# A change to a kernel

A Trainium2 kernel in raw Bass. Each change is traced through the code before it is run; then its result is given, and at the end why.

## The inputs

The reference program's inputs, by name, type and shape:

~~~text
L0_attn_X: float32 [8, 256, 128]
L0_attn_ln1_w: float32 [2, 128]
L0_attn_ln1_b: float32 [2, 128]
L0_attn_ln2_w: float32 [2, 128]
L0_attn_ln2_b: float32 [2, 128]
L0_attn_WQ: float32 [2, 8, 128, 16]
L0_attn_WK: float32 [2, 8, 128, 16]
L0_attn_WV: float32 [2, 8, 128, 16]
L0_attn_gn_w: float32 [2, 128]
L0_attn_gn_b: float32 [2, 128]
L0_attn_WG: float32 [2, 128, 128]
L0_attn_WO: float32 [2, 128, 128]
L0_attn_ffn_w1: float32 [2, 128, 512]
L0_attn_ffn_b1: float32 [2, 512]
L0_attn_ffn_w2: float32 [2, 512, 128]
L0_attn_ffn_b2: float32 [2, 128]
L0_ffn_w_gate: int32 [384, 128]
L0_ffn_w_up: int32 [384, 128]
L0_ffn_w_down: int32 [128, 384]
~~~

## The kernel

This version passes the check below. Parts that the changes do not touch are left out, as marked.

~~~python
from contextlib import ExitStack
import numpy as np
import concourse.bass as bass
from concourse import mybir
F32 = mybir.dt.float32
I32 = mybir.dt.int32
ALU = mybir.AluOpType
ACT = mybir.ActivationFunctionType
AX_X = mybir.AxisListType.X
P = 128
B, S, D = 8, 256, 128
L, H = 2, 8
HD = D // H
FFN = 512
HID = 384
T = S // P
G = 4
NF = FFN // P
NS = HID // P
# ... lines 20 to 52 left out
def retention_kernel(nc, x, ln1_w, ln1_b, ln2_w, ln2_b, WQ, WK, WV, gn_w, gn_b, WG, WO,
# ... lines 54 to 56 left out
    with ctx:
        def sb(name, shape, dt=F32):
            return ctx.enter_context(nc.sbuf_tensor(name, shape, dt))
        def sem(name):
            return ctx.enter_context(nc.semaphore(name))
        def sem2(name):
            return [sem(f"{name}{s}") for s in range(L)]
        xall = sb("xall", [P, B * T, D])
# ... lines 65 to 70 left out
        w1 = [sb(f"w1_{s}", [P, FFN]) for s in range(L)]
        w2 = [sb(f"w2_{s}", [P, NF, D]) for s in range(L)]
        b2 = [sb(f"b2_{s}", [P, D]) for s in range(L)]
        gw = [sb(f"gw{s}", [T * H, D]) for s in range(L)]
        gspread = [sb(f"gspread{s}", [T * H, T, D]) for s in range(L)]
# ... lines 76 to 79 left out
        eps = sb("eps", [P, T])
        qint = [sb(f"qint{k}", [P, NS, P], I32) for k in range(3)]
        qflt = [sb(f"qflt{k}", [P, NS, P]) for k in range(3)]
        sw = [sb(f"sw{k}", [P, NS, P]) for k in range(3)]
        xn = sb("xn", [P, T, D])
        x1 = sb("x1", [P, T, D])
        lin = [xn, x1]
        resid = [sb(f"resid{s}", [P, T, D]) for s in range(L)]
        nst = L * 2 + 1
        st = [sb(f"st{k}", [P, T, 6]) for k in range(nst)]
        mv = [sb(f"mv{k}", [P, T, 2]) for k in range(nst)]
        ve = [sb(f"ve{k}", [P, T]) for k in range(nst)]
        rs = [sb(f"rs{k}", [P, T]) for k in range(nst)]
        nrm = [sb(f"nrm{s}", [P, T, D]) for s in range(L)]
        xT = [sb(f"xT{s}", [P, S]) for s in range(L)]
        rcos = [sb(f"rcos{s}", [P, T, 2 * D]) for s in range(L)]
        rsin = [sb(f"rsin{s}", [P, T, 2 * D]) for s in range(L)]
        qk = [sb(f"qk{s}", [P, T, 2 * D]) for s in range(L)]
        vpad = [sb(f"vpad{s}", [P, T, G, 4, HD]) for s in range(L)]
        gT = [sb(f"gT{s}", [P, S]) for s in range(L)]
        qT = [sb(f"qT{s}", [P, S]) for s in range(L)]
        kT = [sb(f"kT{s}", [P, 2, S]) for s in range(L)]
# ... lines 102 to 110 left out
        yres = [sb(f"yres{s}", [P, T, D]) for s in range(L)]
        yb = [sb(f"yb{s}", [P, T, D]) for s in range(L)]
        ybx = sb("ybx", [P, T, D])
        nrm2 = [sb(f"nrm2_{s}", [P, T, D]) for s in range(L)]
        y2T = [sb(f"y2T{s}", [P, S]) for s in range(L)]
        hT = [sb(f"hT{s}", [P, NF, S]) for s in range(L)]
        snT = sb("snT", [P, S])
        sg = sb("sg", [P, NS, S])
        sh = sb("sh", [P, NS, S])
        osb = sb("osb", [P, T, D])
        SC = ctx.enter_context(nc.psum_tensor("SC", [P, G, 512], F32))
        A = [ctx.enter_context(nc.psum_tensor(f"A{s}", [P, 512], F32)) for s in range(L)]
        F = [ctx.enter_context(nc.psum_tensor(f"F{k}", [P, 512], F32)) for k in range(2)]
        ld_x, ld_msk, ld_vec, ld_rot, ld_spr, ld_q = (sem(n) for n in ("ld_x", "ld_msk", "ld_vec", "ld_rot", "ld_spr", "ld_q"))
        ld_qkv, ld_wg, ld_wo, ld_w1, ld_w2, ld_b2, ld_gw = (
            sem2(n) for n in ("ld_qkv", "ld_wg", "ld_wo", "ld_w1", "ld_w2", "ld_b2", "ld_gw"))
        vec_turned, vec_ready, half_ready, pad_ready, qflt_ready, sw_turned, sw_ready = (
            sem(n) for n in ("vec_turned", "vec_ready", "half_ready", "pad_ready", "qflt_ready", "sw_turned", "sw_ready"))
        wv_sum, wv_mean, wv_ready, gspread_ready = (
            sem2(n) for n in ("wv_sum", "wv_mean", "wv_ready", "gspread_ready"))
        ln_stats, ln_mv, ln_eps, ln_rstd, ln_done = (
# ... lines 132 to 143 stand in the diff
        ffn1_done = [[sem(f"ffn1_done{s}_{k}") for k in range(2)] for s in range(L)]
        h_ready = [[sem(f"h_ready{s}_{k}") for k in range(2)] for s in range(L)]
        s_turned, snT_ready, down_done, side_ready, ybx_ready, stored = (
            sem(n) for n in ("s_turned", "snT_ready", "down_done", "side_ready", "ybx_ready", "stored"))
        gu_done = [sem(f"gu_done{k}") for k in range(NS)]
        sg_ready = [sem(f"sg_ready{k}") for k in range(NS)]
        sh_ready = [sem(f"sh_ready{k}") for k in range(NS)]
        def on(j):
            return not isinstance(j, int) or 0 <= j < B
        def wait(eng, s, value):
            if isinstance(value, int):
                if value > 0:
                    eng.wait_ge(s, value)
            else:
                eng.wait_ge(s, value)
        def passed(eng, s, j):
            wait(eng, s, j + 1)
        def bank_free(eng, *users):
            for s, j in users:
                if on(j):
                    passed(eng, s, j)
                    return
        def run(eng, iteration):
# ... lines 167 to 170 left out
            for i in range(B - 1, N_ITER):
# ... lines 172 to 174 left out
        vp_flat = [vpad[s][:, :, :, :, :].rearrange("p t g a k -> p t g (a k)") for s in range(L)]
        def v_heads(s, t):
# ... lines 177 to 182 stand in the diff
            x_v = x.rearrange("b (t p) d -> p (b t) d", p=P)
            sp.dma_start(xall[:, 0:T, :], x_v[:, 0:T, :]).then_inc(ld_x, 16)
# ... lines 185 to 187 left out
            sp.dma_start(vrow[B1:B1 + L * NF, :], ffn_b1.rearrange("l (n p) -> (l n) p", p=P)).then_inc(ld_vec, 16)
# ... lines 189 to 199 left out
            def iteration(i):
                j = i - 3
                if on(j):
                    passed(sp, x1_ready[1], j)
                    sp.dma_start(o_v[:, bass.ds(j * T, T), :], osb[:, :, :]).then_inc(stored, 16)
            run(sp, iteration)
            sp.wait_ge(stored, 16 * B)
        @block.scalar
        def _(act):
            act.dma_start(wg[0][:, :], WG[0]).then_inc(ld_wg[0], 16)
            act.dma_start(wo[0][:, :], WO[0]).then_inc(ld_wo[0], 16)
            act.dma_start(xall[:, T:, :], x.rearrange("b (t p) d -> p (b t) d", p=P)[:, T:, :]).then_inc(ld_x, 16)
            act.dma_start(spr[:, :, :], spread.rearrange("p (t d) -> p t d", t=T)).then_inc(ld_spr, 16)
            for s in range(L):
                act.dma_start(w1[s][:, :], ffn_w1[s]).then_inc(ld_w1[s], 16)
                act.dma_start(w2[s][:, :, :], ffn_w2[s].rearrange("(n p) d -> p n d", p=P)).then_inc(ld_w2[s], 16)
# ... lines 216 to 218 left out
            def x_affine(s, j):
                passed(act, x_turned[s], j)
                wait(act, g_done[s], j)
                nc.scalar.activation(xT[s][:, :], A[s][:, 0:S], ACT.Identity, bias=col(LN1B + s),
                                     scale=col(LN1W + s)).then_inc(xT_ready[s], 1)
            def gate(s, j):
                passed(act, g_done[s], j)
                wait(act, z_ready[s], j)
                nc.scalar.activation(gT[s][:, :], A[s][:, 0:S], ACT.Silu).then_inc(g_ready[s], 1)
            def values(s, j):
                passed(act, rot_parts[s], j)
                wait(act, y_done[s], j)
                for t in range(T):
                    v = nc.scalar.activation(v_heads(s, t), SC[:, 2 * s + t, 2 * D:3 * D].rearrange(
                        "p (g a k) -> p g a k", g=G, a=2), ACT.Copy)
                v.then_inc(v_ready[s], 1)
            def qk_evacuate(s, j):
                passed(act, qk_turned[s], j)
                wait(act, y_done[s], j)
# ... lines 238 to 241 left out
                k.then_inc(qkT_ready[s], 1)
            def y_evacuate(s, j):
                passed(act, y_done[s], j)
                wait(act, ys_ready[s], j)
                nc.scalar.activation(yT[s][:, :], A[s][:, 0:S], ACT.Copy).then_inc(yT_ready[s], 1)
                wait(act, gvar_done[s], j)
                nc.scalar.activation(ysq[s][:, :], A[s][:, 0:S], ACT.Square).then_inc(ysq_ready[s], 1)
            def y_affine(s, j):
                passed(act, y_turned[s], j)
                wait(act, ffn1_done[s][1], j)
                nc.scalar.activation(y2T[s][:, :], F[s][:, 0:S], ACT.Identity, bias=col(LN2B + s),
                                     scale=col(LN2W + s)).then_inc(y2T_ready[s], 1)
            def ffn_silu(s, k, j):
                wait(act, ffn2_done[s], j)
# ... lines 256 to 262 stand in the diff
                passed(act, s_turned, j)
                wait(act, gu_done[NS - 1], j)
                nc.scalar.activation(snT[:, :], F[1][:, 0:S], ACT.Copy).then_inc(snT_ready, 1)
            def side_silu(k, j):
                passed(act, gu_done[k], j)
                wait(act, sh_ready[k], j)
                nc.scalar.activation(sg[:, k, :], F[SIDE_BANK[k]][:, 0:S], ACT.Silu).then_inc(sg_ready[k], 1)
            def iteration(i):
# ... lines 271 to 311 stand in the diff
        @block.gpsimd
        def _(pool):
# ... lines 314 to 319 left out
            def ln_root(k, j):
                passed(pool, ln_mv[k], j)
                nc.gpsimd.tensor_tensor(ve[k][:, :], mv[k][:, :, 1], eps[:, :], ALU.add).then_inc(ln_eps[k], 1)
                passed(pool, ln_eps[k], j)
                wait(pool, ln_done[k], j)
                nc.gpsimd.tensor_tensor(rs[k][:, :], ve[k][:, :], half[:, 0:T], ALU.pow).then_inc(ln_rstd[k], 1)
            def rotate_sum(s, j):
                passed(pool, rot_parts[s], j)
                wait(pool, state_done[s], j)
                nc.gpsimd.tensor_tensor(qk[s][:, :, :], rcos[s][:, :, :], rsin[s][:, :, :], ALU.add).then_inc(qk_ready[s], 1)
            def group_root(s, j):
                passed(pool, gvar_ready[s], j)
                wait(pool, grstd_turned[s], j)
                nc.gpsimd.tensor_tensor(grs[s][:, :], gve[s][:, :], half[:, :], ALU.pow).then_inc(grstd_ready[s], 1)
            def residual_plus_bias(s, j):
                passed(pool, yres_ready[s], j)
                wait(pool, x1_ready[s], j)
                nc.gpsimd.tensor_tensor(yb[s][:, :, :], yres[s][:, :, :],
                                        b2[s][:, :].unsqueeze(1).broadcast_to([P, T, D]), ALU.add).then_inc(yb_ready[s], 1)
                if s == L - 1:
                    passed(pool, yb_ready[s], j)
                    passed(pool, side_ready, j)
                    nc.gpsimd.tensor_tensor(ybx[:, :, :], yb[s][:, :, :], xall[:, bass.ds(j * T, T), :],
                                            ALU.add).then_inc(ybx_ready, 1)
            def iteration(i):
                j0, j1, j2, j3 = i, i - 1, i - 2, i - 3
                if on(j0):
                    rotate_sum(0, j0)
# ... lines 348 to 367 stand in the diff
            pool.wait_ge(ld_b2[1], 16)
            ln_root(0, 0)
            ln_root(1, 0)
            run(pool, iteration)
        @block.vector
        def _(dve):
            def ln_statistics(k, src, j):
                wait(dve, ln_eps[k], j)
                if not isinstance(j, int):
                    passed(dve, ld_x, j)
                for t in range(T):
                    b = nc.vector.bn_stats(st[k][:, t, :], src(t))
                b.then_inc(ln_stats[k], 1)
                dve.wait_ge(ld_x, 32)
                passed(dve, ln_stats[k], j)
                for t in range(T):
                    b = nc.vector.bn_aggr(mv[k][:, t, :], st[k][:, t, :])
                b.then_inc(ln_mv[k], 1)
            def ln_normalise(k, dst, src, j):
                passed(dve, ln_rstd[k], j)
                for t in range(T):
                    b = nc.vector.tensor_scalar(dst[:, t, :], src(t), mv[k][:, t, 0:1], rs[k][:, t:t + 1],
                                                ALU.subtract, ALU.mult)
                b.then_inc(ln_done[k], 1)
            def x_tile(j):
                return lambda t: xall[:, bass.ds(j * T + t, 1), :].rearrange("p a d -> p (a d)")
            def tile_of(buf):
                return lambda t: buf[:, t, :]
            def input_stats(j):
                ln_statistics(0, x_tile(j), j)
            def input_norm(j):
                if not (isinstance(j, int) and j == 0):
                    passed(dve, s_turned, j - 1)
                    passed(dve, resid_ready[0], j - 1)
                ln_normalise(0, xn, x_tile(j), j)
            def ln1_stats(s, j):
                passed(dve, [ln_done[0], x1_ready[0]][s], j)
                ln_statistics(1 + s, tile_of(lin[s]), j)
            def ln1_norm(s, j):
                wait(dve, x_turned[s], j)
                ln_normalise(1 + s, nrm[s], tile_of(lin[s]), j)
            def keep_residual(s, j):
                passed(dve, ln_done[1 + s], j)
                wait(dve, yres_ready[s], j)
                nc.vector.tensor_copy(resid[s][:, :, :], lin[s][:, :, :]).then_inc(resid_ready[s], 1)
            def rotate(s, j):
                passed(dve, qkv_done[s], j)
                wait(dve, qk_ready[s], j)
                q = SC[:, 2 * s:2 * s + 2, 0:2 * D]
                nc.vector.tensor_tensor(rcos[s][:, :, :], q, rot[:, 0, :, :], ALU.mult)
                for t in range(T):
                    pairs = SC[:, 2 * s + t, 0:2 * D].rearrange("p (n a) -> p n a", a=2)[:, :, ::-1]
                    r = nc.vector.tensor_tensor(rsin[s][:, t, :].rearrange("p (n a) -> p n a", a=2), pairs,
                                                rot[:, 1, t, :].rearrange("p (n a) -> p n a", a=2), ALU.mult)
                r.then_inc(rot_parts[s], 1)
            def mask_state(s, j):
                passed(dve, state_done[s], j)
# ... lines 425 to 437 stand in the diff
                nc.vector.tensor_scalar(gve[s][:, :], A[s][:, 0:T * H], EPS, None, ALU.add).then_inc(gvar_ready[s], 1)
            def group_rstd(s, j):
                passed(dve, grstd_turned[s], j)
                wait(dve, grstd_spread[s], j)
                nc.vector.tensor_copy(grT[s][:, :], A[s][0:T * H, 0:P]).then_inc(grstdT_ready[s], 1)
            def gate_y(s, j):
                passed(dve, grstd_spread[s], j)
                passed(dve, yT_ready[s], j)
                nc.vector.tensor_tensor(ys[s][:, :], A[s][:, 0:S], yT[s][:, :], ALU.mult).then_inc(ys_ready[s], 1)
                passed(dve, ys_ready[s], j)
                passed(dve, g_ready[s], j)
                wait(dve, o_done[s], j)
                nc.vector.scalar_tensor_tensor(out=zT[s][:, :], in0=ys[s][:, :], scalar=col(GNB + s), in1=gT[s][:, :],
                                               op0=ALU.add, op1=ALU.mult).then_inc(z_ready[s], 1)
            def add_residual(s, j):
                passed(dve, o_done[s], j)
                passed(dve, resid_ready[s], j)
                wait(dve, yb_ready[s], j)
                nc.vector.tensor_tensor(yres[s][:, :, :], A[s][:, 0:S].rearrange("p (t d) -> p t d", t=T),
                                        resid[s][:, :, :], ALU.add).then_inc(yres_ready[s], 1)
            def ln2_stats(s, j):
                passed(dve, yres_ready[s], j)
                ln_statistics(3 + s, tile_of(yres[s]), j)
            def ln2_norm(s, j):
                wait(dve, y_turned[s], j)
                ln_normalise(3 + s, nrm2[s], tile_of(yres[s]), j)
            def layer0_out(j):
# ... lines 465 to 478 stand in the diff
                wait(dve, down_done, j)
# ... lines 480 to 486 stand in the diff
                for k in range(3):
                    q = nc.vector.tensor_scalar(qflt[k][:, :, :], qint[k][:, :, :], QSCALE, None, ALU.mult)
                q.then_inc(qflt_ready, 1)
            def side_weights_out():
                dve.wait_ge(sw_turned, 1)
                for k in range(2):
                    nc.vector.tensor_copy(sw[k][:, :, :], SC[:, 2 + k, 0:NS * P].rearrange("p (n q) -> p n q", n=NS))
                nc.vector.tensor_copy(sw[2][:, :, :], F[0][:, 0:NS * P].rearrange("p (n q) -> p n q", n=NS)).then_inc(sw_ready, 1)
            def centre_values(s):
                dve.wait_ge(ld_qkv[s], 48)
                nc.vector.tensor_reduce(vmean[s][:, :], wqkv[s][:, 2, :, :], AX_X, ALU.add).then_inc(wv_sum[s], 1)
# ... lines 498 to 500 left out
                nc.vector.tensor_tensor(wqkv[s][:, 2, :, :], wqkv[s][:, 2, :, :],
                                        vmean[s][:, :].unsqueeze(2).broadcast_to([P, H, HD]), ALU.add).then_inc(wv_ready[s], 1)
            def spread_weights(s):
                dve.wait_ge(ld_gw[s], 16)
                nc.vector.tensor_tensor(gspread[s][:, :, :], spr[:, :, :],
                                        gw[s][:, :].unsqueeze(1).broadcast_to([T * H, T, D]), ALU.mult).then_inc(gspread_ready[s], 1)
            def iteration(i):
                j0, j1, j2, j3 = i, i - 1, i - 2, i - 3
                if on(j1):
                    ln2_norm(0, j1)
                if on(j0):
# ... lines 512 to 567 stand in the diff
            nc.vector.tensor_copy(vcol[:, :], A[0][:, 0:NVEC]).then_inc(vec_ready, 1)
            input_norm(0)
            ln1_stats(0, 0)
            ln1_norm(0, 0)
# ... lines 572 to 580 left out
        def _(pe):
            mm = nc.tensor.matmul
            def x_turn(s, j):
                passed(pe, ln_done[1 + s], j)
                bank_free(pe, (yres_ready[s], j - 1))
                for t in range(T):
                    m = nc.tensor.transpose(A[s][:, t * P:(t + 1) * P], nrm[s][:, t, :], ident)
# ... lines 588 to 595 stand in the diff
                m.then_inc(qkv_done[s], 1)
                mm(A[s][:, 0:S], wg[s][:, :], xT[s][:, :], start=True, stop=True).then_inc(g_done[s], 1)
            def qk_turn(s, j):
                passed(pe, qk_ready[s], j)
                passed(pe, g_ready[s], j)
                for c in range(2):
                    for t in range(T):
# ... lines 603 to 627 stand in the diff
                        for g in range(G):
                            head = vp_flat[s][:, t, g, 32 * r:32 * r + 32]
                            mm(A[s][32 * g:32 * g + 32, t * P:(t + 1) * P], head, sc[s][:, g, r * T + t, :],
                               start=(r == 0 and t == 0), stop=(r == 1 and t == 0), skip_group_check=True)
                mm(A[s][:, P:2 * P], stm[s][:, :], qT[s][:, P:2 * P], start=False, stop=True,
                   skip_group_check=True).then_inc(y_done[s], 1)
            def variance(s, j):
                passed(pe, ysq_ready[s], j)
                for t in range(T):
                    m = mm(A[s][:, t * H:(t + 1) * H], ysq[s][:, t * P:(t + 1) * P], msk[:, HEADMEAN:HEADMEAN + H],
                           start=True, stop=True)
                m.then_inc(gvar_done[s], 1)
# ... lines 640 to 647 left out
            def project_out(s, j):
                passed(pe, z_ready[s], j)
                for t in range(T):
                    m = mm(A[s][:, t * P:(t + 1) * P], zT[s][:, t * P:(t + 1) * P], wo[s][:, :], start=True, stop=True)
                m.then_inc(o_done[s], 1)
            def y_turn(s, j):
                passed(pe, ln_done[3 + s], j)
                for t in range(T):
                    m = nc.tensor.transpose(F[s][:, t * P:(t + 1) * P], nrm2[s][:, t, :], ident)
                m.then_inc(y_turned[s], 1)
# ... lines 658 to 673 stand in the diff
                    m = nc.tensor.transpose(F[1][:, t * P:(t + 1) * P], xn[:, t, :], ident)
                m.then_inc(s_turned, 1)
            def side_in(k, j):
                passed(pe, snT_ready, j)
                b = F[SIDE_BANK[k]]
                mm(b[:, 0:S], sw[0][:, k, :], snT[:, :], start=True, stop=True)
                mm(b[:, S:2 * S], sw[1][:, k, :], snT[:, :], start=True, stop=True).then_inc(gu_done[k], 1)
            def side_down(j):
                for k in range(NS):
# ... lines 683 to 689 stand in the diff
                pe.wait_ge(qflt_ready, 1)
                for k in range(3):
                    b = [SC[:, 2, :], SC[:, 3, :], F[0][:, :]][k]
# ... lines 693 to 696 left out
            def iteration(i):
# ... lines 698 to 774 stand in the diff
            pe.wait_ge(vec_ready, 1)
# ... lines 776 to 799 left out
~~~

## The check

Each version is built for the chip and then run in the instruction-level simulator with its race detector on. The run must end, and the outputs must be finite and agree with the reference within bounds. A version can fail by a data race, a semaphore race, a deadlock, NaN or inf, wrong values, a read of memory that it has not written, or a refusal by the build. The simulator fills memory that was never written with NaN and refuses most reads of bytes that still belong to an earlier tile. The race detector takes semaphore waits and drains, with what follows from them, as order. Queue order serves between TensorE's matmuls and transposes, except in the row-tile case below; on another engine it does not order a compute instruction's write after an earlier compute instruction's read, whatever the distance. It also counts as data races, when nothing orders them, two engines on one PSUM bank and 32-partition quadrant, reads included; two matmuls from different row tiles of one tiling mode into one bank and quadrant; and two Pool instructions in which different Q7 cores both read or both write the same 16 partitions, the cores being counted from each operand's start partition. A wait on an engine's compute instruction covers its earlier compute instructions. Most reads of SBUF or PSUM bytes last written under another tensor's name are refused, padding included.

## Change 1, to the kernel above

~~~diff
--- before.py
+++ after.py
@@ -132,12 +132,12 @@
             [sem(f"{n}{k}") for k in range(nst)] for n in ("ln_stats", "ln_mv", "ln_eps", "ln_rstd", "ln_done"))
         x_turned, xT_ready, qkv_done, g_done, rot_parts, qk_ready, v_ready, g_ready = (
             sem2(n) for n in ("x_turned", "xT_ready", "qkv_done", "g_done", "rot_parts", "qk_ready", "v_ready", "g_ready"))
-        qk_turned, qkT_ready, state_done, scores_done, state_ready, scores_ready, y_done, yT_ready, ysq_ready = (
-            sem2(n) for n in ("qk_turned", "qkT_ready", "state_done", "scores_done", "state_ready", "scores_ready",
-                              "y_done", "yT_ready", "ysq_ready"))
+        qk_turned, qkT_ready, state_done, scores_done, state_ready, y_done, yT_ready, ysq_ready = (
+            sem2(n) for n in ("qk_turned", "qkT_ready", "state_done", "scores_done", "state_ready", "y_done", "yT_ready", "ysq_ready"))
         gvar_done, gvar_ready, grstd_ready, grstd_turned, grstdT_ready, grstd_spread, ys_ready, z_ready, o_done, yres_ready = (
             sem2(n) for n in ("gvar_done", "gvar_ready", "grstd_ready", "grstd_turned", "grstdT_ready", "grstd_spread",
                               "ys_ready", "z_ready", "o_done", "yres_ready"))
+        scores_first, scores_second = sem2("scores_first"), sem2("scores_second")
         resid_ready = sem2("resid_ready")
         yb_ready, y_turned, y2T_ready, ffn2_done, x1_ready = (
             sem2(n) for n in ("yb_ready", "y_turned", "y2T_ready", "ffn2_done", "ffn_out"))
@@ -177,6 +177,8 @@
             v = vpad[s][:, t, :, :, :]
             return v[:, :, 0::3, :]
         SIDE_BANK = [1, 0, 0]
+        FFN_BANK = [[1, 0], [0, 1]]
+        MASK_ORDER = [[(2, 3), (0, 1)], [(0, 1), (2, 3)]]
         block = ctx.enter_context(nc.Block())
         @block.sync
         def _(sp):
@@ -256,7 +258,7 @@
                 passed(act, ffn1_done[s][k], j)
                 for r in range(2):
                     n = 2 * k + r
-                    h = nc.scalar.activation(hT[s][:, n, :], F[k][:, r * S:(r + 1) * S], ACT.Silu,
+                    h = nc.scalar.activation(hT[s][:, n, :], F[FFN_BANK[s][k]][:, r * S:(r + 1) * S], ACT.Silu,
                                              bias=col(B1 + s * NF + n))
                 h.then_inc(h_ready[s][k], 1)
             def side_input(j):
@@ -271,41 +273,36 @@
                 j0, j1, j2, j3 = i, i - 1, i - 2, i - 3
                 if on(j0):
                     x_affine(0, j0)
-                if on(j1):
-                    y_affine(0, j1)
-                if on(j0):
                     side_input(j0)
                     gate(0, j0)
                 if on(j1):
+                    y_affine(0, j1)
+                if on(j0):
+                    values(0, j0)
+                if on(j3):
+                    y_evacuate(1, j3)
+                if on(j1):
                     ffn_silu(0, 0, j1)
-                if on(j0):
-                    values(0, j0)
-                if on(j1):
                     ffn_silu(0, 1, j1)
                 if on(j0):
+                    side_silu(0, j0)
                     qk_evacuate(0, j0)
+                    side_silu(1, j0)
+                    side_silu(2, j0)
                 if on(j2):
                     x_affine(1, j2)
-                if on(j0):
-                    side_silu(0, j0)
-                if on(j2):
                     gate(1, j2)
-                if on(j0):
-                    side_silu(1, j0)
+                if on(j3):
+                    y_affine(1, j3)
                 if on(j2):
                     values(1, j2)
-                if on(j3):
-                    y_affine(1, j3)
+                if on(j0):
+                    y_evacuate(0, j0)
+                if on(j3):
                     ffn_silu(1, 0, j3)
+                    ffn_silu(1, 1, j3)
                 if on(j2):
                     qk_evacuate(1, j2)
-                if on(j3):
-                    ffn_silu(1, 1, j3)
-                if on(j0):
-                    y_evacuate(0, j0)
-                    side_silu(2, j0)
-                if on(j2):
-                    y_evacuate(1, j2)
             act.wait_ge(vec_ready, 1)
             act.wait_ge(pad_ready, 1)
             run(act, iteration)
@@ -348,20 +345,21 @@
                 if on(j1):
                     residual_plus_bias(0, j1)
                 if on(j3):
+                    group_root(1, j3)
+                if on(j1):
+                    ln_root(2, j1)
+                if on(j3):
                     ln_root(4, j3)
                 if on(j2):
                     rotate_sum(1, j2)
-                if on(j1):
-                    ln_root(2, j1)
-                if on(j3):
-                    residual_plus_bias(1, j3)
+                if on(i + 1):
+                    ln_root(0, i + 1)
                 if on(j0):
                     group_root(0, j0)
                 if on(i + 1):
-                    ln_root(0, i + 1)
                     ln_root(1, i + 1)
-                if on(j2):
-                    group_root(1, j2)
+                if on(j3):
+                    residual_plus_bias(1, j3)
                 if on(j0):
                     ln_root(3, j0)
             pool.wait_ge(ld_b2[0], 16)
@@ -425,13 +423,15 @@
                 wait(dve, y_done[s], j)
                 nc.vector.tensor_tensor(stm[s][:, :], A[s][:, 0:D], msk[:, SAMEHEAD:SAMEHEAD + P],
                                         ALU.mult).then_inc(state_ready[s], 1)
-            def mask_scores(s, j):
-                passed(dve, scores_done[s], j)
+            def mask_scores(s, k, j):
+                if k == 0:
+                    passed(dve, scores_done[s], j)
+                    wait(dve, y_done[s], j)
                 causal = msk[:, CAUSAL:CAUSAL + P].unsqueeze(1).broadcast_to([P, 2 * T, P])
-                for g in range(G):
+                for g in MASK_ORDER[s][k]:
                     m = nc.vector.tensor_tensor(sc[s][:, g, :, :], SC[:, g, :].rearrange("p (a n) -> p a n", n=P),
                                                 causal, ALU.mult)
-                m.then_inc(scores_ready[s], 1)
+                m.then_inc([scores_first, scores_second][k][s], 1)
             def group_variance(s, j):
                 passed(dve, gvar_done[s], j)
                 wait(dve, grstd_ready[s], j)
@@ -465,14 +465,14 @@
                 passed(dve, ffn2_done[0], j)
                 passed(dve, yb_ready[0], j)
                 wait(dve, resid_ready[1], j)
-                nc.vector.tensor_tensor(x1[:, :, :], F[0][:, 0:S].rearrange("p (t d) -> p t d", t=T),
+                nc.vector.tensor_tensor(x1[:, :, :], F[1][:, 0:S].rearrange("p (t d) -> p t d", t=T),
                                         yb[0][:, :, :], ALU.add).then_inc(x1_ready[0], 1)
             def layer1_out(j):
                 passed(dve, ffn2_done[1], j)
                 passed(dve, ybx_ready, j)
                 if on(j - 1):
                     wait(dve, stored, 16 * j)
-                nc.vector.tensor_tensor(osb[:, :, :], F[0][:, 0:S].rearrange("p (t d) -> p t d", t=T),
+                nc.vector.tensor_tensor(osb[:, :, :], F[1][:, 0:S].rearrange("p (t d) -> p t d", t=T),
                                         ybx[:, :, :], ALU.add).then_inc(x1_ready[1], 1)
             def side_product(k, j):
                 passed(dve, sg_ready[k], j)
@@ -480,7 +480,7 @@
                 nc.vector.tensor_tensor(sh[:, k, :], F[SIDE_BANK[k]][:, S:2 * S], sg[:, k, :], ALU.mult).then_inc(sh_ready[k], 1)
             def side_out(j):
                 passed(dve, down_done, j)
-                nc.vector.tensor_tensor(xall[:, bass.ds(j * T, T), :], F[1][:, 0:S].rearrange("p (t d) -> p t d", t=T),
+                nc.vector.tensor_tensor(xall[:, bass.ds(j * T, T), :], F[0][:, 0:S].rearrange("p (t d) -> p t d", t=T),
                                         xall[:, bass.ds(j * T, T), :], ALU.add).then_inc(side_ready, 1)
             def side_weights():
                 dve.wait_ge(ld_q, 48)
@@ -512,56 +512,62 @@
                     rotate(0, j0)
                 if isinstance(i, int) and i == 0:
                     side_weights_out()
+                if on(j0):
+                    keep_residual(0, j0)
+                if on(i + 1):
+                    input_stats(i + 1)
+                if on(j3):
+                    group_variance(1, j3)
+                if on(j0):
+                    side_product(0, j0)
+                    side_product(1, j0)
+                    mask_state(0, j0)
                 if on(j3):
                     group_rstd(1, j3)
-                if on(j0):
-                    keep_residual(0, j0)
+                if on(j1):
+                    layer0_out(j1)
+                    ln1_stats(1, j1)
                 if on(j3):
                     gate_y(1, j3)
+                if on(j0):
+                    side_product(2, j0)
+                    mask_scores(0, 0, j0)
+                if on(j3):
                     add_residual(1, j3)
                     ln2_stats(1, j3)
                 if on(j2):
                     keep_residual(1, j2)
-                if on(j1):
-                    layer0_out(j1)
-                    ln1_stats(1, j1)
+                if on(j0):
+                    mask_scores(0, 1, j0)
+                if on(j1):
+                    ln1_norm(1, j1)
                 if on(j3):
                     ln2_norm(1, j3)
                 if on(j2):
                     rotate(1, j2)
-                if on(j0):
-                    side_product(0, j0)
-                    side_product(1, j0)
-                if on(j1):
-                    ln1_norm(1, j1)
-                if on(j0):
-                    mask_state(0, j0)
-                    mask_scores(0, j0)
-                if on(i + 1):
-                    input_stats(i + 1)
-                if on(j2):
-                    mask_state(1, j2)
-                    mask_scores(1, j2)
-                if on(j0):
-                    group_variance(0, j0)
-                    side_product(2, j0)
-                    side_out(j0)
                 if on(i + 1):
                     input_norm(i + 1)
                     ln1_stats(0, i + 1)
                 if on(j0):
-                    group_rstd(0, j0)
+                    group_variance(0, j0)
+                    side_out(j0)
+                if on(j2):
+                    mask_state(1, j2)
                 if on(i + 1):
                     ln1_norm(0, i + 1)
+                if on(j0):
+                    group_rstd(0, j0)
                 if on(j3):
                     layer1_out(j3)
                 if on(j0):
                     gate_y(0, j0)
                 if on(j2):
-                    group_variance(1, j2)
+                    mask_scores(1, 0, j2)
                 if on(j0):
                     add_residual(0, j0)
                     ln2_stats(0, j0)
+                if on(j2):
+                    mask_scores(1, 1, j2)
             dve.wait_ge(ld_x, 32)
             input_stats(0)
             dve.wait_ge(vec_turned, 1)
@@ -588,8 +594,6 @@
                 m.then_inc(x_turned[s], 1)
             def project(s, j):
                 passed(pe, xT_ready[s], j)
-                bank_free(pe, *[[(scores_ready[1], i_of(s, j) - 3), (scores_ready[0], i_of(s, j) - 1)],
-                                [(scores_ready[1], i_of(s, j) - 3), (scores_ready[0], i_of(s, j) - 1)]][s])
                 for t in range(T):
                     m = mm(SC[:, 2 * s + t, 0:3 * D], xT[s][:, t * P:(t + 1) * P],
                            wqkv[s][:, :, :, :].rearrange("p c h k -> p (c h k)"), start=True, stop=True)
@@ -603,25 +607,20 @@
                         m = nc.tensor.transpose(A[s][:, (c * T + t) * P:(c * T + t + 1) * P],
                                                 qk[s][:, t, c * D:(c + 1) * D], ident)
                 m.then_inc(qk_turned[s], 1)
-            def scores(s, j):
+            def state(s, j):
                 passed(pe, qkT_ready[s], j)
                 passed(pe, v_ready[s], j)
-                for k in range(L):
-                    jj = i_of(s, j) - [0, 2][k]
-                    if on(jj):
-                        passed(pe, rot_parts[k], jj)
-                        passed(pe, v_ready[k], jj)
-                bank_free(pe, *[[(scores_ready[1], i_of(s, j) - 3)], [(scores_ready[0], i_of(s, j))]][s])
                 mm(A[s][:, 0:D], qk[s][:, 0, D:2 * D], v_heads(s, 0), start=True, stop=True).then_inc(state_done[s], 1)
-                for r in range(2):
-                    for t in range(T):
-                        for g in range(G):
-                            rows = slice(32 * g, 32 * g + 32)
-                            m = mm(SC[:, g, (r * T + t) * P:(r * T + t + 1) * P], kT[s][rows, r, t * P:(t + 1) * P],
-                                   qT[s][rows, t * P:(t + 1) * P], start=True, stop=True)
-                m.then_inc(scores_done[s], 1)
+            def scores(s, r, t, j):
+                for g in range(G):
+                    rows = slice(32 * g, 32 * g + 32)
+                    m = mm(SC[:, g, (r * T + t) * P:(r * T + t + 1) * P], kT[s][rows, r, t * P:(t + 1) * P],
+                           qT[s][rows, t * P:(t + 1) * P], start=True, stop=True)
+                if (r, t) == (1, T - 1):
+                    m.then_inc(scores_done[s], 1)
             def attend(s, j):
-                passed(pe, scores_ready[s], j)
+                passed(pe, scores_first[s], j)
+                passed(pe, scores_second[s], j)
                 passed(pe, state_ready[s], j)
                 for r in range(2):
                     for t in range(T):
@@ -658,16 +657,16 @@
             def ffn_in(s, k, j):
                 for r in range(2):
                     n = 2 * k + r
-                    m = mm(F[k][:, r * S:(r + 1) * S], w1[s][:, n * P:(n + 1) * P], y2T[s][:, :], start=True, stop=True)
+                    m = mm(F[FFN_BANK[s][k]][:, r * S:(r + 1) * S], w1[s][:, n * P:(n + 1) * P], y2T[s][:, :], start=True, stop=True)
                 m.then_inc(ffn1_done[s][k], 1)
-            def ffn_out(s, j):
+            def ffn_out(s, t, j):
                 passed(pe, h_ready[s][0], j)
                 passed(pe, h_ready[s][1], j)
-                for t in range(T):
-                    for n in range(NF):
-                        m = mm(F[0][:, t * P:(t + 1) * P], hT[s][:, n, t * P:(t + 1) * P], w2[s][:, n, :],
-                               start=(n == 0), stop=(n == NF - 1))
-                m.then_inc(ffn2_done[s], 1)
+                for n in range(NF):
+                    m = mm(F[1][:, t * P:(t + 1) * P], hT[s][:, n, t * P:(t + 1) * P], w2[s][:, n, :],
+                           start=(n == 0), stop=(n == NF - 1))
+                if t == T - 1:
+                    m.then_inc(ffn2_done[s], 1)
             def side_turn(j):
                 passed(pe, ln_done[0], j)
                 for t in range(T):
@@ -683,7 +682,7 @@
                     passed(pe, sh_ready[k], j)
                 for t in range(T):
                     for k in range(NS):
-                        m = mm(F[1][:, t * P:(t + 1) * P], sh[:, k, t * P:(t + 1) * P], sw[2][:, k, :],
+                        m = mm(F[0][:, t * P:(t + 1) * P], sh[:, k, t * P:(t + 1) * P], sw[2][:, k, :],
                                start=(k == 0), stop=(k == NS - 1))
                 m.then_inc(down_done, 1)
             def side_weights():
@@ -698,77 +697,93 @@
                 j0, j1, j2, j3 = i, i - 1, i - 2, i - 3
                 if on(j0):
                     x_turn(0, j0)
-                if on(j1):
-                    bank_free(pe, (x1_ready[1], j3 - 1), (sh_ready[2], j0 - 1))
-                    y_turn(0, j1)
-                if on(j0):
-                    bank_free(pe, (side_ready, j0 - 1))
+                    bank_free(pe, (x1_ready[1], j3 - 1), (x1_ready[0], j1 - 1), (sh_ready[0], j0 - 1))
                     side_turn(j0)
+                    bank_free(pe, (scores_first[1], j3), (scores_second[0], j0 - 1))
                     project(0, j0)
                 if isinstance(i, int) and i == 0:
                     side_weights()
+                if on(j1):
+                    bank_free(pe, (side_ready, j0 - 1))
+                    y_turn(0, j1)
+                if on(j3):
+                    attend(1, j3)
+                if on(j1):
+                    passed(pe, y2T_ready[0], j1)
+                    bank_free(pe, (snT_ready, j0), (x1_ready[1], j3 - 1))
+                    ffn_in(0, 0, j1)
+                    ffn_in(0, 1, j1)
+                if on(j3):
+                    variance(1, j3)
+                if on(j0):
+                    bank_free(pe, (h_ready[0][0], j1), (snT_ready, j0))
+                    side_in(0, j0)
+                    qk_turn(0, j0)
+                    bank_free(pe, (h_ready[0][1], j1), (side_ready, j0 - 1))
+                    side_in(1, j0)
+                    state(0, j0)
+                    bank_free(pe, (scores_second[1], j3), (scores_second[0], j0 - 1))
+                    scores(0, 0, 0, j0)
+                if on(j1):
+                    bank_free(pe, (sh_ready[0], j0), (h_ready[0][0], j1))
+                    ffn_out(0, 0, j1)
+                if on(j0):
+                    scores(0, 0, 1, j0)
+                if on(j1):
+                    ffn_out(0, 1, j1)
                 if on(j3):
                     rstd_turn(1, j3)
-                if on(j1):
-                    passed(pe, y2T_ready[0], j1)
-                    ffn_in(0, 0, j1)
+                if on(j0):
+                    scores(0, 1, 0, j0)
                 if on(j3):
                     rstd_spread(1, j3)
-                if on(j1):
-                    bank_free(pe, (snT_ready, j0), (side_ready, j0 - 1), (h_ready[1][1], j3 - 1))
-                    ffn_in(0, 1, j1)
-                if on(j0):
-                    qk_turn(0, j0)
+                if on(j0):
+                    bank_free(pe, (sh_ready[1], j0))
+                    side_in(2, j0)
+                    scores(0, 1, 1, j0)
                 if on(j3):
                     project_out(1, j3)
-                if on(j1):
-                    ffn_out(0, j1)
                 if on(j2):
                     x_turn(1, j2)
-                if on(j0):
-                    bank_free(pe, (h_ready[0][1], j1), (snT_ready, j0))
-                    side_in(0, j0)
-                if on(j2):
+                    bank_free(pe, (scores_first[0], j0), (scores_second[1], j3))
                     project(1, j2)
-                if on(j0):
-                    bank_free(pe, (x1_ready[0], j1))
-                    side_in(1, j0)
-                    scores(0, j0)
-                if on(j3):
-                    bank_free(pe, (sh_ready[0], j0), (h_ready[0][1], j1), (h_ready[1][1], j3 - 1))
+                if on(j3):
+                    bank_free(pe, (x1_ready[0], j1), (x1_ready[1], j3 - 1))
                     y_turn(1, j3)
-                    bank_free(pe, (sh_ready[1], j0), (x1_ready[0], j1), (x1_ready[1], j3 - 1))
+                if on(j0):
+                    attend(0, j0)
+                if on(j3):
                     passed(pe, y2T_ready[1], j3)
+                    bank_free(pe, (sh_ready[2], j0), (h_ready[0][1], j1), (h_ready[1][0], j3 - 1))
                     ffn_in(1, 0, j3)
+                    ffn_in(1, 1, j3)
+                if on(j0):
+                    variance(0, j0)
                 if on(j2):
                     qk_turn(1, j2)
-                if on(j3):
-                    ffn_in(1, 1, j3)
-                if on(j0):
-                    attend(0, j0)
-                if on(j2):
-                    scores(1, j2)
-                if on(j0):
-                    variance(0, j0)
-                    bank_free(pe, (h_ready[1][0], j3), (sh_ready[1], j0))
-                    side_in(2, j0)
-                    bank_free(pe, (h_ready[1][1], j3), (sh_ready[0], j0))
+                if on(j0):
+                    bank_free(pe, (h_ready[1][0], j3), (sh_ready[2], j0))
                     side_down(j0)
                 if on(j2):
-                    attend(1, j2)
+                    state(1, j2)
+                    bank_free(pe, (scores_second[0], j0), (scores_second[1], j3))
+                    scores(1, 0, 0, j2)
+                if on(j3):
+                    ffn_out(1, 0, j3)
+                if on(j2):
+                    scores(1, 0, 1, j2)
+                if on(j3):
+                    ffn_out(1, 1, j3)
                 if on(j0):
                     rstd_turn(0, j0)
-                if on(j3):
-                    bank_free(pe, (sh_ready[2], j0), (h_ready[1][0], j3))
-                    ffn_out(1, j3)
+                if on(j2):
+                    scores(1, 1, 0, j2)
                 if on(j0):
                     rstd_spread(0, j0)
                 if on(j2):
-                    variance(1, j2)
+                    scores(1, 1, 1, j2)
                 if on(j0):
                     project_out(0, j0)
-            def i_of(s, j):
-                return j + 2 * s
             pe.wait_ge(ld_msk, 16)
             pe.wait_ge(ld_vec, 16 * 6)
             nc.tensor.transpose(A[0][:, 0:NVEC], vrow[:, :], msk[0:NVEC, IDENT:IDENT + NVEC]).then_inc(vec_turned, 1)
~~~

### Trace

1. The hunks in order.
   - Semaphores: `scores_ready` goes; `scores_first` and `scores_second` arrive, one pair per layer.
   - `FFN_BANK`, `MASK_ORDER` added.
   - `ffn_silu` reads `F[FFN_BANK[s][k]]`.
   - ACT iteration reordered.
   - Pool iteration reordered; `group_root(1)` now takes j3.
   - `mask_scores` split in halves k, with a `y_done` wait on k 0.
   - `layer0_out`, `layer1_out` read F[1]; `side_out` reads F[0].
   - DVE iteration reordered; layer 1's `mask_scores` now sits at the end of the iteration and `group_variance` moves to j3.
   - `project` loses its `bank_free`.
   - `scores` split into `state` and four (r, t) pieces; `attend` waits for both halves.
   - `ffn_in`, `ffn_out` and `side_down` change banks; `ffn_out` is split by t.
   - PE iteration reordered with new `bank_free` lists; `i_of` removed.

2. SC banks. Does `project(0, j0)` overwrite unmasked scores in banks 0 and 1? It follows `bank_free(pe, (scores_first[1], j3), (scores_second[0], j0 - 1))`. `MASK_ORDER[1][0]` is (0, 1), exactly the banks written. At i=3, j3=0 gives a wait for 1. At i=1 the second entry gives `scores_second[0]` >= 1, and DVE masks half 0 earlier. `project(1, j2)` writes banks 2 and 3 after `scores_first[0]`, whose order is (2, 3); at i=8 it falls to `scores_second[1]`, j3=5. The full writes in `scores` follow the matching `scores_second`, and `state` waits for `qkT_ready` and `v_ready`, which follow the reads of the projection. Closed.

3. Row tiles. Each `rows = slice(32 * g, 32 * g + 32)` writes bank g alone, so no two row tiles share a bank. The inserted `ffn_out` uses the full array into F[1]. `scores_done` rides on the last piece; the Trainium skill's TensorE page has matmuls completing in program order, so it covers the other pieces. Closed.

4. F[1] along PE: `side_turn(j0)` after `x1_ready[1]`, j3-1 (at i=3 the fallback is `x1_ready[0]`, j1-1=1; at i=1 `sh_ready[0]`, 0); `ffn_in(0, 0)` after `snT_ready`; `side_in(0)` after `h_ready[0][0]`; `ffn_out(0)` after `sh_ready[0]`; `y_turn(1)` after `x1_ready[0]`, j1; `ffn_in(1, 1)` after `y2T_ready[1]`; `ffn_out(1)` after `h_ready[1][1]`. Each wait names the last reader. At i=9 `y_turn(1, 6)` takes `x1_ready[1]`, 5. Closed.

5. F[0]: `y_turn(0)` after `side_ready`, j0-1; `ffn_in(0, 1)` after `y2T_ready[0]`; `side_in(1)` after `h_ready[0][1]`; `side_in(2)` after `sh_ready[1]`; `ffn_in(1, 0)` after `sh_ready[2]`; `side_down` after `h_ready[1][0]`. At i=0 the weights' F[0] transposes must be read before `side_in(1)`; any PE wait on `sw_ready` lies in the left-out lines after the `b = [...]` line, so nothing is claimed there.

6. `sc` reuse: `mask_scores(s, 0, j)` has `wait(dve, y_done[s], j)`, and half 1 follows it on the same queue, so the reads by `attend` for j-1 are over. Closed. The `ys` rewrite follows `grstd_spread`, which PE issues after the previous `project_out`, itself behind `z_ready`. Closed.

7. `x1` and its single buffer. Writer: `layer0_out(j)`, after `wait(dve, resid_ready[1], j)`. With `wait` defined as `eng.wait_ge(s, value)` for a positive int, item j needs j increments. The only increment is `nc.vector.tensor_copy(resid[s]...).then_inc(resid_ready[s], 1)` in `keep_residual(1, ·)`, so items 0 to j-1 must have been kept. Where does the new DVE order put these two?
   New sequence: `rotate(0, j0)`, `keep_residual(0, j0)`, `input_stats(i + 1)`, `group_variance(1, j3)`, `side_product` 0 and 1, `mask_state(0, j0)`, `group_rstd(1, j3)`, `layer0_out(j1)`, `ln1_stats(1, j1)`, `gate_y(1, j3)`, `side_product(2, j0)`, `mask_scores(0, 0, j0)`, `add_residual(1, j3)`, `ln2_stats(1, j3)`, then `keep_residual(1, j2)`.
   The old order had `keep_residual(1, j2)` ahead of `layer0_out(j1)`. It is now behind.

8. Trips by hand for `resid_ready[1]`.
   - i=0: j1 and j2 off. Count 0.
   - i=1: j1=0, `wait(..., 0)` emits nothing, x1 gets item 0. j2=-1, so no `keep_residual(1)`. Count 0.
   - i=2: j1=1, `layer0_out(1)` waits for `resid_ready[1]` >= 1. Count is 0. The increment for item 0 is `keep_residual(1, 0)`, later in the same DVE iteration.
   - Middle, i=5: `layer0_out(4)` would need 4, while `keep_residual(1)` would have run for items 0, 1 and 2 only: 3.
   - i=8: `layer0_out(7)` would need 7 with items 0 to 5 kept: 6.
   The need is one ahead of the supply on every trip from i=2. A register-held i gives the same values through the `else` branch.

9. Could another call supply it? The whole DVE iteration is visible through the diff, and it has one `keep_residual(1, j2)`. The visible prologue calls are `input_stats(0)`, `input_norm(0)`, `ln1_stats(0, 0)` and `ln1_norm(0, 0)`, none of layer 1. A layer 1 copy there would read `x1` before any `layer0_out` and would need `ln_done[2]`. ACT, Pool and PE never increment `resid_ready`. The wait sits on DVE's own queue, which is in order, so DVE cannot reach the later copy. Closed as a failure.

10. Does anything stop earlier? At i=1 DVE's `layer0_out(0)` needs `ffn2_done[0]` and `yb_ready[0]`. PE's `ffn_out(0, ·, 0)` waits for `sh_ready[0]` at 2, and `side_product(0, 1)` is ahead of `layer0_out` on DVE. The PE pieces before `ffn_out(0, 1)` need `qkT_ready[0]` and `v_ready[0]`, supplied by ACT after `rotate`, the first by way of Pool's `rotate_sum`. ACT's `side_silu(0, 1)` follows `ffn_silu(0, 1, 0)`, whose inputs PE has issued before `side_in(0, 1)`. Pool's `residual_plus_bias(0, 0)` needs `yres_ready[0]` from i=0. Trip 1 passes.

11. At i=2 the rest follows DVE: `x1_ready[0]` stays at 1, PE stops at a wait that DVE feeds, such as `scores_first[0]`, and `stored` never reaches 16 * B. The bank handover of steps 2 to 6 shows no earlier race in the printed lines. The circular wait is certain on every schedule, so it ranks first. The forecast is a deadlock in iteration 2, at `layer0_out(1)`.

Verdict before the run: it deadlocks (chance of passing: 2 in 100).

### Result

The version deadlocked.

~~~text
DeadlockException: Deadlock detected!
simulate(): machine quiescent with 10 timeline(s) still parked — deadlock:
  Core 0: DVE waits for an instruction of its own.
  The program has branches, so an instruction said to be still to come may never run.
  Core 0: DVE is stuck at I-1093 (TensorTensor, kernel.py:468): resid_ready1 (Sem217) is 0 and must be >= 1. DVE I-1110 (TensorCopy, kernel.py:410) would add 1, but comes 12 instructions after this wait, on the same engine; 5 more instructions would add to it.
  Core 0: SP is stuck at I-73 (DMACopy, kernel.py:206): ffn_out1 (Sem227) is 0 and must be >= 1. DVE I-1286 (TensorTensor, kernel.py:475) would add 1, but comes 134 instructions after I-1093, where DVE is stuck; 5 more instructions would add to it.
  Core 0: PL is stuck at I-624 (TensorTensor, kernel.py:319): ln_mv2 (Sem142) is 1 and must be >= 2. DVE I-1101 (BNStatsAggregate, kernel.py:382) would add 1, but comes 6 instructions after I-1093, where DVE is stuck; 4 more instructions would add to it.
  Core 0: ACT is stuck at I-221 (Activation, kernel.py:229): g_done1 (Sem167) is 0 and must be >= 1. PE I-2095 (Matmult, kernel.py:601) would add 1, but comes 3 instructions afte
~~~

## Trying a fix

Steps 7 to 9 found this fault: `resid_ready1` is 0 and DVE's line 468 needs 1, while its supplier at line 410 comes 12 instructions later. `layer0_out(j1)` and `ln1_stats(1, j1)` must follow `keep_residual(1, j2)`, which itself needs `add_residual(1, j3)` first.

~~~diff
--- before.py
+++ after.py
@@ -525,17 +525,17 @@
                 if on(j3):
                     group_rstd(1, j3)
+                if on(j3):
+                    gate_y(1, j3)
+                if on(j0):
+                    side_product(2, j0)
+                    mask_scores(0, 0, j0)
+                if on(j3):
+                    add_residual(1, j3)
+                    ln2_stats(1, j3)
+                if on(j2):
+                    keep_residual(1, j2)
                 if on(j1):
                     layer0_out(j1)
                     ln1_stats(1, j1)
-                if on(j3):
-                    gate_y(1, j3)
-                if on(j0):
-                    side_product(2, j0)
-                    mask_scores(0, 0, j0)
-                if on(j3):
-                    add_residual(1, j3)
-                    ln2_stats(1, j3)
-                if on(j2):
-                    keep_residual(1, j2)
                 if on(j0):
                     mask_scores(0, 1, j0)
~~~

Item j2 is now copied before item j1 replaces it in `x1`, so the count meets the wait on every trip. PE reaches `project_out(1, j3)` before it waits for this trip's `x1_ready[0]` at `y_turn(1, j3)`, so `add_residual(1, j3)` is fed. Pool's `ln_root(2, j1)` merely waits longer; `ln_root(4, j3)` follows before DVE's `ln2_norm(1, j3)` needs it. The remaining risk is a hidden race or a bank handover in left-out lines. Chance of passing: 88 in 100.

The patched version passed the check.

The run passes, so the deadlock is gone and the later bank handovers ran clean; no chip ran the patched version. The patch cures the fault. It gives up the place the change gave `layer0_out(j1)` and `ln1_stats(1, j1)`, ahead of `gate_y(1, j3)` and `add_residual(1, j3)`. A second `x1` buffer, with the wait in `layer0_out` lowered by one item, would be another place to mend; the buffer alone would leave the wait as it is. No run tried it.

## Why change 1 failed

The rule is that an engine cannot pass a wait when an increment that it still needs lies behind it on its own queue and nothing else supplies it. The code and the message give it, and the Trainium skill's PSUM page calls VectorE's queue strict FIFO, so a chip would hang too (not run).

Before the change `keep_residual(1, j2)` stood ahead of `layer0_out(j1)` on DVE and supplied the wait, which guards the single buffer `x1`.

The trace in hindsight. The forecast was right. Steps 7 and 8 decided it. Step 5 left the `sw_ready` order at i=0 open because those lines are not printed; the first run stopped in iteration 2 with no earlier fault reported. Step 11 named `scores_first[0]` as a likely stop for PE; the message shows ACT waiting for `g_done1` from PE, which fits PE held before `project(1, 0)`, though the printed part names no PE wait. The failing run left the bank handovers of later trips open; the patched version ran them and passed.

To carry over. When calls in one engine's software-pipelined iteration are reordered, compare the value of each wait that the same engine feeds with the increments that stand ahead of it on that queue, on every trip where the value is above zero. A single buffer whose copy-out moves behind the next item's write on the same queue deadlocks with its guard and loses the uncopied item without it.
